# A change to a kernel

A Trainium2 kernel in Tile for eight cores. Each change is traced through the code before it is run; then its result is given, and at the end why.

## The inputs

From the reference program:

~~~python
kernel_name = 'mk_seq_postln_d2_jaxref_r8_e1020f'
~~~

The reference program's inputs, by name, type and shape, before any split over the cores:

~~~text
L0_attn_x: bfloat16 [16, 512, 128]
L0_attn_k1: bfloat16 [16, 128]
L0_attn_k2: bfloat16 [16, 128]
L0_attn_k3: bfloat16 [16, 128]
L0_attn_a1: bfloat16 [16, 64, 1]
L0_attn_a2: bfloat16 [16, 64, 1]
L0_attn_b1: bfloat16 [16, 64, 1]
L0_attn_b2: bfloat16 [16, 64, 1]
L0_attn_c: bfloat16 [16, 64, 1]
L0_attn_value_weight: bfloat16 [16, 128, 64]
L0_attn_output_weight: bfloat16 [16, 128, 64]
L0_ffn_Wr: bfloat16 [128, 8]
L0_ffn_br: bfloat16 [8]
L0_ffn_W1: bfloat16 [8, 128, 256]
L0_ffn_b1: bfloat16 [8, 256]
L0_ffn_W2: bfloat16 [8, 256, 128]
L0_ffn_b2: bfloat16 [8, 128]
L1_attn_Wqkv: bfloat16 [384, 128]
L1_attn_Wout: bfloat16 [128, 128]
L1_attn_Wpos: bfloat16 [16, 4]
L1_attn_coeffs: bfloat16 [4, 101]
L1_ffn_gate_w: bfloat16 [8, 128]
L1_ffn_shared_gate: bfloat16 [256, 128]
L1_ffn_shared_up: bfloat16 [256, 128]
L1_ffn_shared_down: bfloat16 [128, 256]
L1_ffn_r_gate: bfloat16 [8, 256, 128]
L1_ffn_r_up: bfloat16 [8, 256, 128]
L1_ffn_r_down: bfloat16 [8, 128, 256]
~~~

## The kernel

This version passes the check below. Parts that the changes do not touch are left out, as marked.

~~~python
import numpy as np
import concourse.bass as bass
from concourse import mybir
BF = mybir.dt.bfloat16
FH = mybir.dt.float16
F32 = mybir.dt.float32
ACT = mybir.ActivationFunctionType
OP = mybir.AluOpType
AX = mybir.AxisListType
def input_shard_spec():
    c8 = ("core_a", "core_b", "hbm")
    return {
# ... lines 13 to 18 left out
    }
def _pos_matrix():
    proto = np.linspace(0.0, 1.0, 64).astype(np.float32)
    d = np.abs(np.arange(-511, 513))
    d[-1] = 511
    rel = d.astype(np.float32) / np.float32(511)
    idx = np.clip(np.round(rel * np.float32(63)).astype(np.int64), 0, 63)
    m = np.zeros((64, 1024), np.float32)
    for t in range(64):
        k = idx - t
        m[t] = np.where(k >= 0, proto[np.maximum(k, 0)], 0.0)
    return m.astype(np.float16)
def kernel(tc, ins, outs):
    nc = tc.nc
# ... lines 33 to 39 stand in the diff
        tc.tile_pool(name="dr", bufs=1, space=bass.MemoryType.DRAM) as drp,
    ):
        def const(shape, dt, name):
            return cst.tile(shape, dt, name=name, tag=name)
        def work(shape, dt, name, bufs=2):
            return wrk.tile(shape, dt, name=name, tag=name, bufs=bufs)
        def pw(shape, dt, name):
            return ps.tile(shape, dt, name=name, tag="w", bufs=2)
        def pq(shape, dt, name):
            return ps.tile(shape, dt, name=name, tag="qk", bufs=2)
        def py(shape, dt, name):
            return ps.tile(shape, dt, name=name, tag="y", bufs=1)
        def pv(shape, dt, name):
            return ps.tile(shape, dt, name=name, tag="pv", bufs=1)
        class Stream:
            def __init__(self, name, big, y):
                self.n, self.big, self.y = name, big, y
                self.p = pq if big else pw
            def w(self, shape, dt, name, bufs=1):
                return wrk.tile(shape, dt, name=name, tag=name + self.n, bufs=bufs)
        ident = const([128, 128], BF, "ident")
        iotf = wrk.tile([128, 512], F32, name="iotf", tag="th", bufs=2)
        tri = const([128, 512], BF, "tri")
        identh = const([128, 128], FH, "identh")
        ones1 = const([128, 128], BF, "ones1")
        iw = const([128, 4, 8], F32, "iw")
        pcol = const([128, 1], F32, "pcol")
        mhalf = const([128, 4], F32, "mhalf")
        cblk = const([128, 2], FH, "cblk")
        warm = const([128, 1], F32, "warm")
        b1p = const([128, 256], BF, "b1p")
        b2 = const([128, 128], BF, "b2")
        qz = [const([128, 16, 256], BF, f"qz{i}") for i in range(2)]
        va = [const([128, 4, 16, 9], BF, f"va{i}") for i in range(2)]
        def consts():
            G.memset(ident[:], 1.0)
            G.affine_select(out=ident[:], in_=ident[:], pattern=[[-1, 128]], compare_op=OP.is_equal, fill=0.0, base=0, channel_multiplier=1)
            G.iota(iotf[:], [[1, 512]], base=0, channel_multiplier=0, allow_small_or_imprecise_dtypes=True)
            G.memset(tri[:], 1.0)
            G.affine_select(out=tri[:], in_=tri[:], pattern=[[1, 512]], compare_op=OP.is_ge, fill=0.0, base=0, channel_multiplier=-1)
            G.iota(iw[:], [[0, 4], [-1, 8]], base=8, channel_multiplier=0, allow_small_or_imprecise_dtypes=True)
# ... lines 81 to 90 left out
        xb = [const([128, 4, 128], BF, f"x{b}") for b in range(2)]
# ... lines 92 to 102 left out
        def first_loads():
# ... lines 104 to 106 left out
            Q.dma_start(out=vw[:], in_=ins["L0_attn_value_weight"].rearrange("h w a -> w h a"))
            for i in range(3):
                Q.dma_start(out=kraw[16 * i : 16 * i + 16, :], in_=ins[f"L0_attn_k{i + 1}"][:, :])
            Q.dma_start(out=xb[1][:], in_=xin[1].rearrange("(t p) w -> p t w", p=128))
            Q.dma_start(out=owr[:], in_=ins["L0_attn_output_weight"].rearrange("h w a -> w h a"))
        def small_loads():
            G.dma_start(out=cf[:], in_=ins["L1_attn_coeffs"][:, 0:64])
            G.dma_start(out=wpT[:], in_=ins["L1_attn_Wpos"].rearrange("h f -> f h"), allow_slow_non_contiguous=True)
            G.dma_start(out=pm[:], in_=posm[:, :])
            G.dma_start(out=wr[:], in_=ins["L0_ffn_Wr"][:, :])
            G.dma_start(out=br[:], in_=ins["L0_ffn_br"][None, :])
            G.dma_start(out=b1r, in_=ins["L0_ffn_b1"][:, :])
            G.dma_start(out=b2[0:8, :], in_=ins["L0_ffn_b2"][:, :])
        w1 = const([128, 8, 128, 2], BF, "w1")
        w2 = const([128, 8, 2, 128], BF, "w2")
# ... lines 122 to 127 left out
        def load_w():
            Q.dma_start(out=w1[:], in_=ins["L0_ffn_W1"].rearrange("e d (p c) -> d e p c", c=2))
            Q.dma_start(out=w2[:], in_=ins["L0_ffn_W2"].rearrange("e (p c) d -> p e c d", c=2))
            Q.dma_start(out=wqr[:], in_=ins["L1_attn_Wqkv"].rearrange("(k p) d -> p k d", p=128))
            Q.dma_start(out=wor[:], in_=ins["L1_attn_Wout"][:, :])
            Q.dma_start(out=gwr[:], in_=ins["L1_ffn_gate_w"][:, :])
        def load_ffn1():
            Q.dma_start(out=graw[:, 0:8], in_=ins["L1_ffn_r_gate"].rearrange("e (p c) h -> p e c h", c=2))
            Q.dma_start(out=graw[:, 8], in_=ins["L1_ffn_shared_gate"].rearrange("(p c) h -> p c h", c=2))
            Q.dma_start(out=uraw[:, 0:8], in_=ins["L1_ffn_r_up"].rearrange("e (p c) h -> p e c h", c=2))
            Q.dma_start(out=uraw[:, 8], in_=ins["L1_ffn_shared_up"].rearrange("(p c) h -> p c h", c=2))
            Q.dma_start(out=draw[:, 0:8], in_=ins["L1_ffn_r_down"].rearrange("e h (p c) -> h e p c", c=2))
            Q.dma_start(out=draw[:, 8], in_=ins["L1_ffn_shared_down"].rearrange("h (p c) -> h p c", c=2))
        def evac(dst, src, eng):
            if eng is S:
                S.copy(dst, src)
            else:
                eng.tensor_copy(dst, src)
        def transposes(dst, srcs, ncol, eng=V, scale=None):
# ... lines 147 to 153 stand in the diff
                    S.activation(dst[:, i : i + m, :], p[:, 0:m, :], ACT.Copy, scale=scale)
                else:
                    evac(dst[:, i : i + m, :], p[:, 0:m, :], eng)
                yield
        kT = const([128, 48], BF, "kT")
        owT = const([128, 8, 128], BF, "owT")
        def prep_ow():
            v = wrk.tile([128, 64, 16], BF, name="owp", tag="sl", bufs=2)
            G.tensor_copy(v[:], owr[:].rearrange("w h a -> w a h"))
            return transposes(owT, [v[:, 8 * k : 8 * k + 8, :].rearrange("p a h -> p (a h)") for k in range(8)], 128, S)
        eb = const([128, 16, 896], BF, "eb")
        fdr = drp.tile([16, 1024], BF, name="fdr")
        def prep_pos():
            wps = pw([64, 16], F32, "wps")
            T.matmul(wps[:], lhsT=cf[:], rhs=wpT[:], start=True, stop=True)
            wc = const([64, 16], FH, "wc")
            V.tensor_copy(wc[:], wps[:])
            fsb = wrk.tile([16, 1024], BF, name="fsb", tag="hr", bufs=1)
            for i in range(2):
                fps = pw([16, 512], F32, "fps")
                T.matmul(fps[:], lhsT=wc[:], rhs=pm[:, 512 * i : 512 * i + 512], start=True, stop=True)
                S.activation(fsb[:, 512 * i : 512 * i + 512], fps[:], ACT.Exp)
            Q.dma_start(out=fdr[:], in_=fsb[:])
        def load_eb():
            for h in range(16):
                a = fdr[h, 0:1023]
                src = bass.AP(a.tensor, a.offset, [[1, 128], [1, 896]])
                Q.dma_start(out=eb[:, h, :], in_=src)
# ... lines 182 to 193 stand in the diff
        gT = const([128, 18, 128], BF, "gT")
        uT = const([128, 18, 128], BF, "uT")
        dT = const([128, 18, 128], BF, "dT")
        def prep_ffn1():
# ... lines 198 to 215 stand in the diff
                e = eng[t % len(eng)]
                if e is S:
# ... lines 218 to 227 stand in the diff
        vst = [wrk.tile([128, 4, 64, 16], BF, name=f"vs{b}", tag=("xm", "vs1")[b], bufs=1) for b in range(2)]
        vs = [[vst[b][:, t] for t in range(4)] for b in range(2)]
        x0T = [const([128, 512], BF, f"x0T{b}") for b in range(2)]
        x2T = [const([128, 512], FH, f"x2T{b}") for b in range(2)]
# ... lines 232 to 238 stand in the diff
                T.matmul(z[:, t, :], lhsT=xT[:, 128 * t : 128 * t + 128], rhs=kT[:], start=True, stop=True)
            V.tensor_copy(zs[b][:, :, 0:16], z[:, :, 0:16])
            V.tensor_scalar(zs[b][:, :, 16:48], z[:, :, 16:48], 20.0, -20.0, OP.min, OP.max)
            V.tensor_tensor(zc[b][:, 1], zs[b][:, :, 16:32], zs[b][:, :, 32:48], OP.subtract)
            yield
        def l0v(c, b, engines):
            xT = x0T[b]
            for t in range(4):
                p = c.p([128, 16, 64], F32, "vp")
                for h in (0, 8):
                    T.matmul(p[:, h : h + 8, :], lhsT=xT[:, 128 * t : 128 * t + 128], rhs=vw[:, h : h + 8, :], start=True, stop=True)
                evac(vs[b][t], p[:].rearrange("p h a -> p a h"), engines[t])
                yield
        zc = [const([128, 2, 4, 16], F32, f"zc{b}") for b in range(2)]
        cr = [const([128, 2, 4, 16], BF, f"cr{b}") for b in range(2)]
        p2c = const([128, 4, 8, 2], F32, "p2c")
        def l0c(b, gv):
            z = zs[b][:, :, 0:16].rearrange("p t (r h) -> p t r h", h=2)
            for t in range(4):
                V.tensor_tensor(zc[b][:, 0, t].rearrange("p (r h) -> p r h", h=2), z[:, t], gv[:, 0, t], OP.add)
# ... lines 259 to 262 left out
            S.activation(cr[b][:], zc[b][:], ACT.Exp)
        class L0b:
            def __init__(self, b, y):
                self.b = b
                tag, n = (("msk", 1), ("pr", 6))[b]
                if b == 0:
                    cva = wrk.tile([128, 4, 64, 16], BF, name="cv", tag=tag, bufs=n)
                    self.cvs = [cva[:, t] for t in range(4)]
                else:
                    self.cvs = [wrk.tile([128, 64, 16], BF, name=f"cv{t}", tag=tag, bufs=n)[:] for t in range(4)]
                self.yf, self.o, self.p = y, {}, {}
            def den(self):
                c = cr[self.b]
                self.dp = pw([128, 4, 16], F32, "den")
# ... lines 277 to 281 left out
            def recip(self):
# ... lines 283 to 290 left out
                for u in range(4):
                    for j in range(2):
                        T.matmul(rdp[:, 128 * u : 128 * u + 128], lhsT=rdr[:, j, u].rearrange("p a h -> p (a h)"), rhs=ident[:], start=(j == 0), stop=(j == 1))
                self.rden = work([128, 512], F32, "rden")
                S.copy(self.rden[:], rdp[:])
            def cv(self, t):
                V.tensor_tensor(self.cvs[t], vs[self.b][t], cr[self.b][:, 0, t : t + 1, :].to_broadcast([128, 64, 16]), OP.mult)
            def rv(self, t, eng):
                eng.tensor_tensor(vs[self.b][t], vs[self.b][t], cr[self.b][:, 1, t : t + 1, :].to_broadcast([128, 64, 16]), OP.mult)
            def res(self):
                self.y = self.yf([128, 4, 128], F32, "y0")
                for t in range(4):
                    T.matmul(self.y[:, t, :], lhsT=x0T[self.b][:, 128 * t : 128 * t + 128], rhs=ident[:], start=(t == 0), stop=False, skip_group_check=True)
            def cum(self, k):
                self.p[k] = p = pq([128, 2, 512], F32, "cum")
                for j in range(2):
                    kk = 2 * k + j
                    for t in range(4):
                        T.matmul(p[:, j, 128 * t : 512], lhsT=self.cvs[t][:, 8 * kk : 8 * kk + 8, :], rhs=tri[:, 0 : 512 - 128 * t],
                                 start=(t == 0), stop=False, skip_group_check=True)
                    for t in range(4):
                        T.matmul(p[:, j, 128 * t : 128 * t + 128], lhsT=vs[self.b][t][:, 8 * kk : 8 * kk + 8, :], rhs=ident[:],
                                 start=False, stop=(t == 3), skip_group_check=True)
            def omul(self, k):
                self.o[k] = o = work([128, 2, 512], BF, "o0", bufs=3)
                V.tensor_tensor(o[:], self.p[k][:], self.rden[:].unsqueeze(1).to_broadcast([128, 2, 512]), OP.mult)
            def ymm(self, k):
                for j in range(2):
                    for t in range(4):
                        T.matmul(self.y[:, t, :], lhsT=self.o[k][:, j, 128 * t : 128 * t + 128], rhs=owT[:, 2 * k + j, :],
                                 start=False, stop=(2 * k + j == 7), skip_group_check=True)
        def argmax8(c, l, nt):
            mx = c.w([128, 4], F32, "mx")
            V.tensor_reduce(mx[:, 0:nt], l[:, 0:nt, :], AX.X, OP.max)
            eq = c.w([128, 4, 8], F32, "eq")
            V.tensor_tensor(eq[:, 0:nt], l[:, 0:nt], mx[:, 0:nt].unsqueeze(2).to_broadcast([128, nt, 8]), OP.is_equal)
            V.tensor_tensor(eq[:, 0:nt], eq[:, 0:nt], iw[:, 0:nt], OP.mult)
            m2 = c.w([128, 4], FH, "m2")
            V.tensor_reduce(m2[:, 0:nt], eq[:, 0:nt], AX.X, OP.max)
            return mx, m2
        def bcast_T(c, col, nt, name):
            p = c.p([128, 512], F32, name)
# ... lines 333 to 527 stand in the diff
            ev_ = work([128, 8, 256], BF, "ev", bufs=2)
            with tc.collective(replica_groups=[list(range(8))], shared_outs=[ev_[:]], sems=1) as cc:
                (recv,) = cc.sems
                cc.remote_dma_broadcast_einops(ev_[:], fin[:, 0:nt].rearrange("p t w -> p (t w)"), remote_sem=recv, repeat="R p f -> S p R f")
                cc.wait_inc(recv, 16, acquire=[ev_[:]])
            o = out.rearrange("(r b) (t p) w -> b t p r w", b=2, p=128)[b]
            e = ev_[:].rearrange("p r (t w) -> t p r w", t=nt)
            pending.extend((o[t0 + t], e[t]) for t in range(nt))
        def flush(engines):
            for i, (o, e) in enumerate(pending):
                engines[i % len(engines)].dma_start(out=o, in_=e)
            pending.clear()
        def drive(main, side, k, drain=True):
            for _ in main:
                for _ in range(k):
                    next(side, None)
            if drain:
                for _ in side:
                    pass
        def run(g):
            for _ in g:
                pass
        def chain(*gs):
            for g in gs:
                yield from g
        x1 = [const([128, 4, 128], FH, f"x1_{b}") for b in range(2)]
        x2 = [const([128, 4, 128], FH, f"x2_{b}") for b in range(2)]
# ... lines 555 to 574 stand in the diff
            T.transpose(abp[:], sraw[:], ident[0:5, 0:5])
            abf = const([128, 5], F32, "abf")
            V.tensor_scalar(abf[:, 0:4:2], abp[:, 0:4:2], float(1.0 / (511.0 * TWOPI)), None, OP.mult)
            V.tensor_scalar(abf[:, 1:4:2], abp[:, 1:4:2], float(1.0 / TWOPI), None, OP.mult)
            small_loads()
            lx = l0x(B, 0)
            sinv = []
            for f in range(2):
                sarg = wrk.tile([128, 512], F32, name="sarg", tag="pr", bufs=6)
                skk = wrk.tile([128, 512], F32, name="skk", tag="pr", bufs=6)
                sv = wrk.tile([128, 512], FH, name="sinv", tag="o0", bufs=3)
                V.tensor_scalar(sarg[:], iotf[:], abf[:, 2 * f : 2 * f + 1], abf[:, 2 * f + 1 : 2 * f + 2], OP.mult, OP.add)
                V.tensor_scalar(skk[:], sarg[:], MAGIC, None, OP.add)
                V.scalar_tensor_tensor(skk[:], skk[:], MAGIC, sarg[:], OP.subtract, OP.subtract)
                S.activation(sv[:], skk[:], ACT.Sin, scale=float(-TWOPI))
                sinv.append(sv)
                if f == 0:
                    next(lx)
                    V.tensor_copy(cblk[0:64, 0:1], abp[0:64, 4:5])
                    V.tensor_copy(cblk[64:128, 1:2], abp[64:128, 4:5])
            S.activation(warm[:], warm[:], ACT.Exp)
            run(transposes(kT[:].rearrange("p (o k) -> p o k", o=1), [kraw[:]], 48))
            lx1 = l0x(B, 1)
            lv = l0v(A, 0, [S, V, S, V])
            next(lv)
            pps = pw([128, 4, 2, 2], F32, "pps")
            for f in range(2):
                for t in range(4):
                    T.matmul(pps[:, t, f, :], lhsT=sinv[f][:, t * 128 : t * 128 + 128], rhs=cblk[:], start=True, stop=True)
# ... lines 604 to 606 left out
            with tc.collective(replica_groups=[list(range(8))], shared_outs=[gat[:]], sems=1) as cc:
                (recv,) = cc.sems
                cc.remote_dma_broadcast_einops(gat[:], mine[:], remote_sem=recv, repeat="R p f -> S p R f")
# ... lines 610 to 612 left out
            next(lx)
            next(lx1)
# ... lines 615 to 621 left out
            b0, b1 = L0b(0, py), L0b(1, pv)
            b0.den()
            b0.cv(0)
            b0.rv(0, G)
            b0.recip()
            b0.cv(1)
            next(lv1)
            next(lv1)
            b0.rv(1, G)
            b0.cv(2)
            b0.cv(3)
            run(ow)
            b0.rv(2, V)
            b0.rv(3, V)
            next(lv1)
            next(lv1)
            b1.den()
            for t in range(2):
                b1.cv(t)
                b1.rv(t, G)
            b0.res()
            b0.cum(0)
# ... lines 644 to 647 left out
            b0.cum(1)
            b0.omul(0)
            b0.ymm(0)
            b1.cv(2)
            b1.rv(2, G)
            b0.cum(2)
            b0.omul(1)
            b1.cv(3)
            b1.rv(3, G)
            b0.ymm(1)
            b1.recip()
            b0.cum(3)
            b0.omul(2)
            b0.ymm(2)
            b1.res()
# ... lines 663 to 669 stand in the diff
                    G.memset(qz[i][:, h : h + 8], 0.0)
        def l0_rest():
            for k in range(1, 4):
# ... lines 673 to 712 stand in the diff
~~~

## The check

Each version is built for the chip and then run in the instruction-level simulator with its race detector on. The run must end, and the outputs must be finite and agree with the reference within bounds. A version can fail by a data race, a semaphore race, a deadlock, NaN or inf, wrong values, a read of memory that it has not written, or a refusal by the build. The simulator fills memory that was never written with NaN and refuses most reads of bytes that still belong to an earlier tile. Tile gives a tile its slot at its first write; tiles of one tag take their slots in the order in which the code first writes them, while other ready work may be reordered; a deadlock over slots is found when the kernel is built.

## Change 1, to the kernel above

~~~diff
--- before.py
+++ after.py
@@ -33,7 +33,7 @@
     out = outs[0]
     V, S, G, T, Q = nc.vector, nc.scalar, nc.gpsimd, nc.tensor, nc.sync
     with (
-        tc.manual_schedule(engines={mybir.EngineType.SP}),
+        tc.manual_schedule(),
         tc.sbuf_pool(name="cst", bufs=1) as cst,
         tc.sbuf_pool(name="wrk", bufs=2) as wrk,
         tc.psum_pool(name="ps", bufs=2) as ps,
@@ -147,7 +147,7 @@
             n = len(srcs)
             for i in range(0, n, 4):
                 m = min(4, n - i)
-                p = pw([128, 4, ncol], BF, "tps")
+                p = pq([128, 4, ncol], BF, "tps")
                 for j in range(m):
                     T.transpose(p[:, j, :], srcs[i + j], ident[0:ncol, 0:ncol])
                 if scale is not None:
@@ -182,12 +182,12 @@
         wT = const([128, 4, 128], BF, "wT")
         gwT = const([128, 8], BF, "gwT")
         def prep_attn1():
-            p = pw([128, 4, 128], BF, "tps")
+            p = pq([128, 4, 128], BF, "tps")
             for j in range(3):
                 T.transpose(p[:, j, :], wqr[:, j, :], ident[:])
             T.transpose(p[:, 3, :], wor[:], ident[:])
             S.copy(wT[:], p[:])
-            p2 = pw([128, 8], BF, "gwp")
+            p2 = pq([128, 8], BF, "gwp")
             T.transpose(p2[:], gwr[:], ident[0:8, 0:8])
             S.copy(gwT[:], p2[:])
             yield
@@ -198,18 +198,28 @@
             yield from transposes(gT, [graw[:, i // 2, i % 2, :] for i in range(18)], 128, S)
             yield from transposes(uT, [uraw[:, i // 2, i % 2, :] for i in range(18)], 128, S)
             yield from transposes(dT, [draw[:, i // 2, :, i % 2] for i in range(18)], 128, scale=0.5)
-        def layernorm(c, s, o, nt, eng):
+        def layernorm(c, s, o, nt, eng, mp=None, run_=False):
             st = c.w([128, 4, 6], F32, "st")
             mv = c.w([128, 4, 2], F32, "mv")
             rs = c.w([128, 4], F32, "rs")
             nm = c.w([128, 4], F32, "nm")
+            ve = c.w([128, 4], F32, "ve")
             for t in range(nt):
                 V.bn_stats(st[:, t, :], s[:, t, :])
+                if t % 2:
+                    yield
             for t in range(nt):
                 V.bn_aggr(mv[:, t, :], st[:, t, :])
-            ve = c.w([128, 4], F32, "ve")
-            V.tensor_scalar(ve[:, 0:nt], mv[:, 0:nt, 1], 1e-5, None, OP.add)
+            if mp is None:
+                V.tensor_scalar(ve[:, 0:nt], mv[:, 0:nt, 1], 1e-5, None, OP.add)
+            else:
+                V.tensor_tensor(ve[:, 0:nt], mv[:, 0:nt, 1], mp[1][:, 0:nt], OP.mult)
+                V.tensor_scalar(ve[:, 0:nt], ve[:, 0:nt], 1e-5, None, OP.add)
             G.tensor_tensor(rs[:, 0:nt], ve[:, 0:nt], mhalf[:, 0:nt], OP.pow)
+            yield
+            yield
+            if mp is not None:
+                V.tensor_tensor(rs[:, 0:nt], rs[:, 0:nt], mp[0][:, 0:nt], OP.mult)
             if S in eng:
                 V.scalar_tensor_tensor(nm[:, 0:nt], mv[:, 0:nt, 0], -1.0, rs[:, 0:nt], OP.mult, OP.mult)
             for t in range(nt):
@@ -218,10 +228,13 @@
                     S.activation(o[:, t, :], s[:, t, :], ACT.Identity, scale=rs[:, t : t + 1], bias=nm[:, t : t + 1])
                 else:
                     e.tensor_scalar(o[:, t, :], s[:, t, :], mv[:, t, 0:1], rs[:, t : t + 1], OP.subtract, OP.mult)
+                if t % 2:
+                    yield
         def transpose_x(c, dst, src, idn, dt, nt=4, eng=V):
             p = c.p([128, 4, 128], dt, "xtp")
             for t in range(nt):
                 T.transpose(p[:, t, :], src[:, t, :], idn[:])
+            yield
             evac(dst[:, 0 : 128 * nt].rearrange("p (t n) -> p t n", t=nt), p[:, 0:nt, :], eng)
         def xt_tile(c, name, dt):
             return wrk.tile([128, 512], dt, name=name, tag="xT" + c.n, bufs=2)
@@ -232,7 +245,7 @@
         zs = [const([128, 4, 48], F32, f"zs{b}") for b in range(2)]
         def l0x(c, b):
             xT = x0T[b]
-            transpose_x(c, xT, xb[b], ident, BF, eng=S if b == 0 else V)
+            run(transpose_x(c, xT, xb[b], ident, BF, eng=S if b == 0 else V))
             yield
             z = c.p([128, 4, 48], F32, "z")
             for t in range(4):
@@ -333,195 +346,258 @@
             for t in range(nt):
                 T.matmul(p[:, 128 * t : 128 * t + 128], lhsT=col[:, t : t + 1].to_broadcast([128, 128]), rhs=identh[:], start=True, stop=True)
             return p
-        def ffn0(c, b, x1, x2, ln):
+        GX = (1, 4, 6)
+        GH = (2, 6)
+        def ffn0(c, b, x1, x2, ln, e1):
             xT = xt_tile(c, "x1T", FH)
-            transpose_x(c, xT, x1, identh, FH)
+            yield from transpose_x(c, xT, x1, identh, FH, eng=e1)
+            yield
             l = c.p([128, 4, 8], F32, "l0")
             for t in range(4):
                 T.matmul(l[:, t, :], lhsT=xT[:, 128 * t : 128 * t + 128], rhs=wr[:], start=True, stop=False)
                 T.matmul(l[:, t, :], lhsT=ones1[0:1, :], rhs=br[:], start=False, stop=True)
+            yield
             mx, m2 = argmax8(c, l, 4)
             d = c.w([128, 4, 8], F32, "ld")
             V.tensor_tensor(d[:], l[:], mx[:].unsqueeze(2).to_broadcast([128, 4, 8]), OP.subtract)
             S.activation(d[:], d[:], ACT.Exp)
             yield
             ip = bcast_T(c, m2, 4, "idp")
+            yield
             idx = work([128, 512], FH, "idx")
-            V.tensor_copy(idx[:], ip[:])
-            yield
+            evac(idx[:], ip[:], e1)
+            dn = c.w([128, 4], F32, "dn")
+            V.tensor_reduce(dn[:], d[:], AX.X, OP.add)
+            mp = c.w([128, 4], F32, "mp")
+            V.reciprocal(mp[:], dn[:])
+            mq = c.w([128, 4], F32, "mq")
+            V.tensor_tensor(mq[:], mp[:], mp[:], OP.mult)
+            yield
+            dg = work([128, 4, 128], FH, "dg", bufs=1)
             m = wrk.tile([128, 8, 512], FH, name="msk", tag="msk", bufs=1)
             xm = wrk.tile([128, 8, 512], FH, name="xm", tag="xm", bufs=1)
-            for e in (6, 7, 0, 1, 2, 3, 4, 5):
-                V.tensor_scalar(m[:, e, :], idx[:], float(8 - e), None, OP.is_equal)
-                (G if e > 5 else V).tensor_tensor(xm[:, e, :], xT[:], m[:, e, :], OP.mult)
-                if e % 4 == 1:
-                    yield
             ohT = work([128, 512], BF, "ohT", bufs=1)
-            V.tensor_scalar(ohT[:], idx[:], pcol[:], None, OP.is_equal)
-            mp = c.w([128, 4], F32, "mp")
-            V.tensor_reduce(mp[:], d[:], AX.X, OP.add)
-            V.reciprocal(mp[:], mp[:])
-            yield
             h = work([128, 2, 512], BF, "h0", bufs=1)
             pc = [c.p([128, 512], F32, "hp") for _ in range(2)]
-            for e in (0, 1, 2, 3, 4, 5, 6, 7):
+            def hp(e):
                 for i in range(2):
                     T.matmul(pc[i][:], lhsT=w1[:, e, :, i], rhs=xm[:, e, :], start=(e == 0), stop=False)
-                if e % 2:
-                    yield
+            for e in GX:
+                V.tensor_scalar(m[:, e, :], idx[:], float(8 - e), None, OP.is_equal)
+                G.tensor_tensor(xm[:, e, :], xT[:], m[:, e, :], OP.mult)
+            order = [e for e in range(8) if e not in GX]
+            late = {2: GX[0:1], 4: GX[1:2]}
+            for n, e in enumerate(order):
+                V.tensor_scalar(m[:, e, :], idx[:], float(8 - e), None, OP.is_equal)
+                V.tensor_tensor(xm[:, e, :], xT[:], m[:, e, :], OP.mult)
+                if n:
+                    hp(order[n - 1])
+                for g in late.get(n, ()):
+                    hp(g)
+                if n < 4:
+                    S.activation(dg[:, n, :], identh[:], ACT.Copy, scale=dn[:, n : n + 1])
+                yield
+            V.tensor_scalar(ohT[:], idx[:], pcol[:], None, OP.is_equal)
+            hp(order[-1])
+            hp(GX[2])
             for i in range(2):
                 T.matmul(pc[i][:], lhsT=b1p[:].rearrange("k (p c) -> k p c", c=2)[:, :, i], rhs=ohT[:], start=False, stop=True)
-                if i == 0 and c.big:
+            yield
+            y = c.y([128, 4, 128], F32, "y1")
+            for t in range(4):
+                T.matmul(y[:, t, :], lhsT=ohT[:, 128 * t : 128 * t + 128], rhs=b2[:], start=(t == 0), stop=False, skip_group_check=True)
+                T.matmul(y[:, t, :], lhsT=dg[:, t, :], rhs=x1[:, t, :], start=False, stop=False, skip_group_check=True)
+            for i in range(2):
+                if i == 0 and e1 is S:
                     S.activation(h[:, i, :], pc[i][:], ACT.Relu)
                 else:
                     V.tensor_scalar(h[:, i, :], pc[i][:], 0.0, None, OP.max)
             yield
-            y = c.y([128, 4, 128], F32, "y1")
-            for t in range(4):
-                T.matmul(y[:, t, :], lhsT=ohT[:, 128 * t : 128 * t + 128], rhs=b2[:], start=(t == 0), stop=False, skip_group_check=True)
-            for e in (0, 1, 2, 6, 3, 4, 5, 7):
-                hm = work([128, 2, 512], BF, "hmg" if e > 5 else "hm", bufs=2)
-                (G if e > 5 else V).tensor_tensor(hm[:], h[:], m[:, e : e + 1, :].to_broadcast([128, 2, 512]), OP.mult)
+            yield from select_out(y, h, m, lambda e, i: w2[:, e, i, :], 4)
+            yield
+            yield from layernorm(c, y, x2, 4, ln, (mp, mq))
+            yield
+        def select_out(y, h, m, w, nt):
+            n = 128 * nt
+            order = [e for e in range(8) if e not in GH] + list(GH)
+            hms = {}
+            def hm_(e):
+                hms[e] = work([128, 2, 512], BF, "hmg" if e in GH else "hm", bufs=2)
+                (G if e in GH else V).tensor_tensor(hms[e][:, :, 0:n], h[:, :, 0:n], m[:, e : e + 1, 0:n].to_broadcast([128, 2, n]), OP.mult)
+            def ym_(e, last):
                 for i in range(2):
-                    for t in range(4):
-                        T.matmul(y[:, t, :], lhsT=hm[:, i, 128 * t : 128 * t + 128], rhs=w2[:, e, i, :],
-                                 start=False, stop=(e == 7 and i == 1), skip_group_check=True)
-                yield
-            s = work([128, 4, 128], F32, "s", bufs=1)
-            for t in range(4):
-                V.scalar_tensor_tensor(s[:, t, :], y[:, t, :], mp[:, t : t + 1], x1[:, t, :], OP.mult, OP.add)
-            layernorm(c, s, x2, 4, ln)
-            yield
+                    for t in range(nt):
+                        T.matmul(y[:, t, :], lhsT=hms[e][:, i, 128 * t : 128 * t + 128], rhs=w(e, i),
+                                 start=False, stop=(last and i == 1), skip_group_check=True)
+            for e in GH:
+                hm_(e)
+            for k, e in enumerate(order):
+                if e not in GH:
+                    hm_(e)
+                if k:
+                    ym_(order[k - 1], False)
+                yield
+            ym_(order[-1], True)
         def qkv(c, b, x2, res, e1):
             xT = x2T[b]
-            transpose_x(c, xT, x2, identh, FH, eng=e1)
+            yield from transpose_x(c, xT, x2, identh, FH, eng=e1)
+            yield
             xR = xt_tile(c, "x2R", FH)
             V.tensor_copy(xR[:].rearrange("p (t n) -> p t n", t=4), xT[:].rearrange("p (t n) -> p t n", t=4)[:, :, ::-1])
             qT = work([128, 512], BF, "qT")
             kT_ = work([128, 512], BF, "kT_")
-            yield
             p = c.p([128, 512], F32, "qp")
             T.matmul(p[:], lhsT=wT[:, 0, :], rhs=xT[:], start=True, stop=True)
+            yield
             evac(qT[:], p[:], V)
             p = c.p([128, 512], F32, "qp")
             T.matmul(p[:], lhsT=wT[:, 1, :], rhs=xR[:], start=True, stop=True)
+            res.extend((qT, kT_, va[b]))
+            yield
             evac(kT_[:], p[:], e1)
-            yield
             p = c.p([128, 4, 128], F32, "vp1")
             for t in range(4):
                 T.matmul(p[:, t, :], lhsT=xR[:, 128 * t : 128 * t + 128], rhs=wT[:, 2, :], start=True, stop=True)
+            yield
             evac(va[b][:, :, :, 0:8], p[:].rearrange("p t (h d) -> p t h d", h=16), e1)
-            res.extend((qT, kT_, va[b]))
             yield
         def load_qz(qh, qT):
             for h in range(16):
                 Q.dma_start(out=qz[qh][8 * h : 8 * h + 8, h, :], in_=qT[8 * h : 8 * h + 8, 256 * qh : 256 * qh + 256])
         SC = float(8.0 ** -0.5)
-        cnt = [0]
         ready = set()
-        def attn(b, r, o1):
-            qT, kT_, va = r
-            for qh in range(2):
-                acc = pv([128, 2, 16, 9], F32, "acc")
-                first = True
-                for gp in range(2):
-                    for k in range(2):
-                        h0 = 8 * gp + 4 * k
-                        for jt in range(4):
-                            s = pq([128, 4, 256], F32, "sc")
-                            for i in (0, 2):
-                                T.matmul(s[:, i : i + 2, :], lhsT=kT_[:, 128 * jt : 128 * jt + 128],
-                                         rhs=qz[qh][:, h0 + i : h0 + i + 2, :], start=True, stop=True)
-                            pr = work([128, 4, 256], BF, "pr", bufs=6)
-                            S.activation(pr[:], s[:], ACT.Exp, scale=SC)
-                            off = 384 - 128 * jt + 256 * qh
-                            ebv = eb[:, h0 : h0 + 4, off : off + 256]
-                            eng = G if cnt[0] % 4 == 3 else V
-                            cnt[0] += 1
-                            prv = pr[:]
-                            eng.tensor_tensor(prv, prv, ebv, OP.mult)
-                            for i in range(4):
-                                for it in range(2):
-                                    T.matmul(acc[:, it, h0 + i, :], lhsT=pr[:, i, 128 * it : 128 * it + 128], rhs=va[:, jt, h0 + i, :],
-                                             start=first, stop=(jt == 3), skip_group_check=True)
-                                    first = False
-                            yield
+        units = [(b, qh, h0, jt) for b in range(2) for qh in range(2) for h0 in (0, 4, 8, 12) for jt in range(4)]
+        sc, pr, acc = {}, {}, {}
+        r = [[], []]
+        def u_scores(n):
+            b, qh, h0, jt = units[n]
+            sc[n] = pq([128, 4, 256], F32, "sc")
+            for i in (0, 2):
+                T.matmul(sc[n][:, i : i + 2, :], lhsT=r[b][1][:, 128 * jt : 128 * jt + 128],
+                         rhs=qz[qh][:, h0 + i : h0 + i + 2, :], start=True, stop=True)
+        def u_exp(n):
+            pr[n] = work([128, 4, 256], BF, "pr", bufs=6)
+            S.activation(pr[n][:], sc.pop(n)[:], ACT.Exp, scale=SC)
+        def on_pool(n):
+            return n % 4 == 2
+        def u_bias(n):
+            b, qh, h0, jt = units[n]
+            off = 384 - 128 * jt + 256 * qh
+            (G if on_pool(n) else V).tensor_tensor(pr[n][:], pr[n][:], eb[:, h0 : h0 + 4, off : off + 256], OP.mult)
+        def u_values(n):
+            b, qh, h0, jt = units[n]
+            if n % 16 == 0:
+                acc[0] = pv([128, 2, 16, 9], F32, "acc")
+            a, p = acc[0], pr.pop(n)
+            for i in range(4):
+                for it in range(2):
+                    T.matmul(a[:, it, h0 + i, :], lhsT=p[:, i, 128 * it : 128 * it + 128], rhs=r[b][2][:, jt, h0 + i, :],
+                             start=(n % 16 == 0 and i == 0 and it == 0), stop=(jt == 3), skip_group_check=True)
+            if n % 16 == 15:
                 rc = work([128, 2, 16], F32, "rc")
-                V.reciprocal(rc[:], acc[:, :, :, 8])
-                V.tensor_tensor(o1[:, 2 * qh : 2 * qh + 2, :].rearrange("p t (h d) -> p t h d", h=16), acc[:, :, :, 0:8],
+                V.reciprocal(rc[:], a[:, :, :, 8])
+                V.tensor_tensor(o1[b][:, 2 * qh : 2 * qh + 2, :].rearrange("p t (h d) -> p t h d", h=16), a[:, :, :, 0:8],
                                 rc[:].unsqueeze(3).to_broadcast([128, 2, 16, 8]), OP.mult)
                 ready.add((b, qh))
-        def proj(c, b, o1, x3, t0, nt, eng):
+        def proj(c, b, o1, x3, t0, nt, eng, e1):
             oT = xt_tile(c, "oT", BF)
-            transpose_x(c, oT, o1[:, t0 : t0 + nt], ident, BF, nt)
+            yield from transpose_x(c, oT, o1[:, t0 : t0 + nt], ident, BF, nt, e1)
+            yield
             p = c.y([128, 4, 128], F32, "yp")
             for t in range(nt):
                 T.matmul(p[:, t, :], lhsT=oT[:, 128 * t : 128 * t + 128], rhs=wT[:, 3, :], start=True, stop=False)
                 T.matmul(p[:, t, :], lhsT=x2T[b][:, 128 * (t0 + t) : 128 * (t0 + t) + 128], rhs=identh[:], start=False, stop=True)
-            layernorm(c, p, x3[:, t0 : t0 + nt], nt, eng)
-            yield
-        def ffn1(c, x3, fin, t0, nt, eng):
+            yield
+            yield from layernorm(c, p, x3[:, t0 : t0 + nt], nt, eng)
+            yield
+        def ffn1(c, x3, fin, t0, nt, eng, e1):
             n = 128 * nt
             x3v = x3[:, t0 : t0 + nt]
             xT = xt_tile(c, "x3T", FH)
-            transpose_x(c, xT, x3v, identh, FH, nt)
+            yield from transpose_x(c, xT, x3v, identh, FH, nt, e1)
+            yield
             l = c.p([128, 4, 8], F32, "l1")
             for t in range(nt):
                 T.matmul(l[:, t, :], lhsT=xT[:, 128 * t : 128 * t + 128], rhs=gwT[:], start=True, stop=True)
+            yield
             mx, m2 = argmax8(c, l, nt)
             sg = c.w([128, 4], F32, "sg")
             S.activation(sg[:, 0:nt], mx[:, 0:nt], ACT.Tanh, scale=0.5)
             sgh = c.w([128, 4], FH, "sgh")
             V.tensor_scalar(sgh[:, 0:nt], sg[:, 0:nt], 0.5, 0.5, OP.mult, OP.add)
+            y = c.y([128, 4, 128], F32, "y2")
+            for t in range(nt):
+                T.matmul(y[:, t, :], lhsT=xT[:, 128 * t : 128 * t + 128], rhs=identh[:], start=(t == 0), stop=False, skip_group_check=True)
             yield
             ip = bcast_T(c, m2, nt, "idp")
+            sp = bcast_T(c, sgh, nt, "scp")
+            yield
             idx = work([128, 512], FH, "idx")
-            V.tensor_copy(idx[:, 0:n], ip[:, 0:n])
-            sp = bcast_T(c, sgh, nt, "scp")
+            evac(idx[:, 0:n], ip[:, 0:n], e1)
             xsT = xt_tile(c, "xsT", FH)
             V.tensor_tensor(xsT[:, 0:n], xT[:, 0:n], sp[:, 0:n], OP.mult)
             m = wrk.tile([128, 8, 512], FH, name="msk", tag="msk", bufs=1)
             xm = wrk.tile([128, 8, 512], FH, name="xm", tag="xm", bufs=1)
             yield
-            y = c.y([128, 4, 128], F32, "y2")
-            for t in range(nt):
-                T.matmul(y[:, t, :], lhsT=xT[:, 128 * t : 128 * t + 128], rhs=identh[:], start=(t == 0), stop=False, skip_group_check=True)
-            def swiglu(ci, pairs, h):
-                gp = c.p([128, 512], F32, "gp")
-                up = c.p([128, 512], F32, "up")
-                for i, (e, xx) in enumerate(pairs):
-                    st, sp_ = i == 0, i == len(pairs) - 1
-                    T.matmul(gp[:, 0:n], lhsT=gT[:, 2 * e + ci, :], rhs=xx, start=st, stop=sp_)
-                    T.matmul(up[:, 0:n], lhsT=uT[:, 2 * e + ci, :], rhs=xx, start=st, stop=sp_)
-                th = work([128, 512], F32, "th")
-                S.activation(th[:, 0:n], gp[:, 0:n], ACT.Tanh, scale=0.5)
-                sl = work([128, 512], F32, "sl")
-                V.scalar_tensor_tensor(sl[:, 0:n], th[:, 0:n], 1.0, gp[:, 0:n], OP.add, OP.mult)
-                V.tensor_tensor(h[:, ci, 0:n], sl[:, 0:n], up[:, 0:n], OP.mult)
+            class Glu:
+                def __init__(self, ci, h):
+                    self.ci, self.h = ci, h
+                    self.g = c.p([128, 512], F32, "gp")
+                    self.u = c.p([128, 512], F32, "up")
+                def mm(self, e, xx, first, last):
+                    T.matmul(self.g[:, 0:n], lhsT=gT[:, 2 * e + self.ci, :], rhs=xx, start=first, stop=last)
+                    T.matmul(self.u[:, 0:n], lhsT=uT[:, 2 * e + self.ci, :], rhs=xx, start=first, stop=last)
+                def act(self):
+                    self.th = work([128, 512], F32, "th")
+                    S.activation(self.th[:, 0:n], self.g[:, 0:n], ACT.Tanh, scale=0.5)
+                def mul(self):
+                    sl = work([128, 512], F32, "sl")
+                    V.scalar_tensor_tensor(sl[:, 0:n], self.th[:, 0:n], 1.0, self.g[:, 0:n], OP.add, OP.mult)
+                    V.tensor_tensor(self.h[:, self.ci, 0:n], sl[:, 0:n], self.u[:, 0:n], OP.mult)
+            def mask(e, eng):
+                V.tensor_scalar(m[:, e, 0:n], idx[:, 0:n], float(8 - e), None, OP.is_equal)
+                eng.tensor_tensor(xm[:, e, 0:n], xsT[:, 0:n], m[:, e, 0:n], OP.mult)
             hs = work([128, 2, 512], BF, "h0", bufs=1)
+            hr = work([128, 2, 512], BF, "hr", bufs=1)
+            g = Glu(0, hs)
+            g.mm(8, xT[:, 0:n], True, True)
+            for e in GX:
+                mask(e, G)
+            yield
+            g.act()
+            mask(0, V)
+            yield
+            g.mul()
+            yield
+            g = Glu(1, hs)
+            g.mm(8, xT[:, 0:n], True, True)
+            mask(2, V)
+            yield
+            g.act()
+            mask(3, V)
+            yield
+            g.mul()
+            yield
+            order = [e for e in range(8) if e not in GX] + list(GX)
             for ci in range(2):
-                swiglu(ci, [(8, xT[:, 0:n])], hs)
-                for e in range(4 * ci, 4 * ci + 4):
-                    V.tensor_scalar(m[:, e, 0:n], idx[:, 0:n], float(8 - e), None, OP.is_equal)
-                    (G if e % 4 == 3 else V).tensor_tensor(xm[:, e, 0:n], xsT[:, 0:n], m[:, e, 0:n], OP.mult)
-                yield
-            for ci in range(2):
-                for t in range(nt):
-                    T.matmul(y[:, t, :], lhsT=hs[:, ci, 128 * t : 128 * t + 128], rhs=dT[:, 16 + ci, :],
-                             start=False, stop=False, skip_group_check=True)
-            hr = work([128, 2, 512], BF, "hr", bufs=1)
-            for ci in range(2):
-                swiglu(ci, [(e, xm[:, e, 0:n]) for e in range(8)], hr)
-                yield
-            for e in (0, 1, 2, 6, 3, 4, 5, 7):
-                hm = work([128, 2, 512], BF, "hmg" if e > 5 else "hm", bufs=2)
-                (G if e > 5 and nt == 4 else V).tensor_tensor(hm[:, :, 0:n], hr[:, :, 0:n], m[:, e : e + 1, 0:n].to_broadcast([128, 2, n]), OP.mult)
-                for ci in range(2):
-                    for t in range(nt):
-                        T.matmul(y[:, t, :], lhsT=hm[:, ci, 128 * t : 128 * t + 128], rhs=dT[:, 2 * e + ci, :],
-                                 start=False, stop=(e == 7 and ci == 1), skip_group_check=True)
-                yield
-            layernorm(c, y, fin, nt, eng)
+                g = Glu(ci, hr)
+                for k, e in enumerate(order):
+                    g.mm(e, xm[:, e, 0:n], k == 0, k == 7)
+                    if ci == 0 and k in (0, 1):
+                        mask((5, 7)[k], V)
+                    if ci == 0 and k in (2, 4):
+                        for t in range(nt):
+                            T.matmul(y[:, t, :], lhsT=hs[:, k // 4, 128 * t : 128 * t + 128], rhs=dT[:, 16 + k // 4, :],
+                                     start=False, stop=False, skip_group_check=True)
+                    if k % 2:
+                        yield
+                g.act()
+                yield
+                g.mul()
+                yield
+            yield from select_out(y, hr, m, lambda e, i: dT[:, 2 * e + i, :], nt)
+            yield
+            yield from layernorm(c, y, fin, nt, eng)
             yield
         pending = []
         def send(b, fin, t0, nt):
@@ -555,20 +631,20 @@
         x3 = [const([128, 4, 128], FH, f"x3_{b}") for b in range(2)]
         o1 = [const([128, 4, 128], BF, f"o1_{b}") for b in range(2)]
         fin = [const([128, 4, 128], BF, f"fin{i}") for i in range(4)]
-        A = Stream("a", True, py)
+        A = Stream("a", True, pv)
         B = Stream("b", False, pv)
         C = Stream("b", False, py)
-        def tail(c, b, f, t0, nt, e1, e2):
-            while (b, t0 // 2) not in ready:
-                yield
-            yield from proj(c, b, o1[b], x3[b], t0, nt, e1)
-            yield from ffn1(c, x3[b], fin[f], t0, nt, e2)
-            send(b, fin[f], t0, nt)
+        F = Stream("a", False, py)
+        def tail(c, b, f, t0, nt, eng, e1):
+            while any((b, (t0 + t) // 2) not in ready for t in range(nt)):
+                yield
+            yield from proj(c, b, o1[b], x3[b], t0, nt, eng, e1)
+            yield from ffn1(c, x3[b], fin[f], t0, nt, eng, e1)
+            for t in range(0, nt, 2):
+                send(b, fin[f][:, t : t + 2], t0 + t, 2)
         MAGIC = 12582912.0
         TWOPI = 2 * np.pi
-        ET = mybir.EngineType
-        r0, r1 = [], []
-        with tc.manual_schedule(engines={ET.PE, ET.DVE, ET.Activation, ET.Pool, ET.SP}):
+        if True:
             first_loads()
             consts()
             abp = pw([128, 5], BF, "abp")
@@ -663,7 +739,7 @@
             b1.cum(0)
             b0.omul(3)
             b0.ymm(3)
-            layernorm(A, b0.y, x1[0], 4, [V])
+            ln0 = layernorm(F, b0.y, x1[0], 4, [S])
             for i in range(2):
                 G.memset(va[i][:, :, :, 8:9], 1.0)
                 for h in (0, 8):
@@ -673,40 +749,50 @@
                 b1.cum(k)
                 yield
                 b1.omul(k - 1)
+                yield
                 b1.ymm(k - 1)
                 yield
             b1.omul(3)
+            yield
             b1.ymm(3)
             yield
-            layernorm(B, b1.y, x1[1], 4, [S])
-            yield
-        side = chain(l0_rest(), prep_attn1(), prep_ffn1())
-        drive(ffn0(A, 0, x1[0], x2[0], [V]), side, 1, False)
-        drive(qkv(A, 0, x2[0], r0, S), side, 1, False)
-        side = chain(side, ffn0(C, 1, x1[1], x2[1], [V]), qkv(C, 1, x2[1], r1, V), tail(C, 0, 0, 0, 2, [V], [V]))
+            yield from layernorm(B, b1.y, x1[1], 4, [S])
+            yield
+        side = chain(prep_attn1(), l0_rest(), prep_ffn1())
+        drive(chain(ln0, ffn0(F, 0, x1[0], x2[0], [S], S), qkv(F, 0, x2[0], r[0], S)), side, 1, False)
         for qh in range(2):
-            load_qz(qh, r0[0])
-        q1 = False
-        for n, _ in enumerate(attn(0, r0, o1[0])):
+            load_qz(qh, r[0][0])
+        side = chain(side, ffn0(C, 1, x1[1], x2[1], [V], S), qkv(C, 1, x2[1], r[1], V), tail(C, 0, 0, 0, 4, [V], S))
+        side2 = tail(C, 1, 1, 0, 2, [V], V)
+        u_scores(0)
+        q1 = 0
+        for n in range(len(units) + 3):
+            if n + 1 == 32:
+                while len(r[1]) < 3 or q1 < 1:
+                    next(side)
+                    if r[1] and q1 == 0:
+                        load_qz(0, r[1][0])
+                        q1 = 1
+                next(side)
+                load_qz(1, r[1][0])
+            if n + 1 < len(units):
+                u_scores(n + 1)
+            if n < len(units):
+                u_exp(n)
+                if on_pool(n):
+                    u_bias(n)
+            if 1 <= n <= len(units) and not on_pool(n - 1):
+                u_bias(n - 1)
             next(side, None)
-            if n % 4 == 3:
+            if n % 2:
                 next(side, None)
-            if r1 and not q1 and n >= 16:
-                load_qz(0, r1[0])
-                q1 = True
-        while not r1:
-            next(side)
-        if not q1:
-            load_qz(0, r1[0])
-        load_qz(1, r1[0])
-        side = chain(side, tail(C, 0, 1, 2, 2, [V], [V]), tail(C, 1, 2, 0, 2, [V], [V]))
-        for n, _ in enumerate(attn(1, r1, o1[1])):
-            next(side, None)
-            if n % 2 == 1:
-                next(side, None)
-            if n >= 16:
+            if n >= 16 and r[1] and q1 == 0:
+                load_qz(0, r[1][0])
+                q1 = 1
+            if n >= 3:
+                u_values(n - 3)
+            if n > 48:
                 flush([Q])
         run(side)
-        flush([Q])
-        run(tail(A, 1, 3, 2, 2, [V], [V]))
+        drive(tail(A, 1, 2, 2, 2, [S], S), side2, 1)
         flush([Q, S])
~~~

### Trace

1. Hunks in order.
- `tc.manual_schedule()` now names no engine list, and the inner `with tc.manual_schedule(engines={...})` becomes `if True:`.
- `transposes` and `prep_attn1` move from tag "w" to tag "qk".
- `layernorm`, `transpose_x`, `qkv` and `proj` become finer generators. `layernorm` gains `mp`.
- `ffn0` gets `dg`, tag "dg", bufs=1, and interleaves masks with matmuls. `select_out` is new.
- Attention becomes `u_scores`, `u_exp`, `u_bias`, `u_values` over 64 units, with tags "qk", "pr" and "pv".
- `ffn1` gets class `Glu`.
- Streams: A takes `pv`; F is new, tag suffix "a", using `pw` and `py`. `tail` gets `e1` and sends two tiles at a time.
- The end becomes `drive(tail(A, 1, 2, 2, 2, [S], S), side2, 1)`, where it used to run a single tail alone.

2. PSUM space. "w" has 2 slots, "qk" has 2 slots of `[128, 4, 256]` F32 = 4096 bytes = 2 banks, "y" and "pv" have one each. With one bank for each "w" slot that is 2 + 4 + 1 + 1 = 8. The moved BF transposes of `[128, 4, 128]` are 1 KiB and fit a "qk" slot. No growth.

3. Does `prep_attn1` block on "qk"? On entry `b1.cum(0)` holds one slot until `b1.omul(0)` in `l0_rest`. `p` takes the other, and `S.copy(wT[:], p[:])` frees it; `p2` then takes the freed slot, and `S.copy(gwT[:], p2[:])` frees it for `cum(1)`. `omul(0)` frees the first before `cum(2)`. At most two are live at a time.

4. Is "y" held across `ln0` and F's `ffn0`? `b0.y` is last read by the last normalise of `ln0`, which the chain puts before `y = c.y([128, 4, 128], F32, "y1")`. On the side, `b1.y` is in "pv" and ends with `layernorm(B, b1.y, ...)`. Main has 6 steps of `ln0`, 29 of `ffn0` and 6 of `qkv`, 41 in all; the side needs about 34. So "pv" is free before `acc` is first written at n=3.

5. New algebra in `ffn0`. `dn` is the softmax sum and `mp = 1/dn`. The `y` group adds `dn * x1` by `T.matmul(y[:, t, :], lhsT=dg[:, t, :], rhs=x1[:, t, :], ...)`, so `y = dn * (x1 + mp * f)`. Variance scaled by `mq = mp*mp`, and `rs` multiplied by `mp`, restore the old normalisation, epsilon included. `dg[:, 0..3]` is written for n = 0..3 in the `order` loop, `order` being (0, 2, 3, 5, 7), before the matmuls. All four columns exist. The expert matmuls: `hp(0)` at n=1; `hp(2)` and `hp(1)` at n=2; `hp(3)` at n=3; `hp(5)` and `hp(4)` at n=4; then 7 and 6. Eight in all, with e == 0 the first. Right.

6. Attention by hand. n=0: `u_scores(0)` is already out, then `u_scores(1)`, `u_exp(0)`. n=1: `u_scores(2)` needs the slot of unit 0, whose last reader `u_exp(0)` is already issued. At n=3, `u_values(0)` takes `acc[0]`. "pr" holds units n-3 to n, four of six slots. At n=66, `u_values(63)` is last. `acc` rotates at n%16 == 15, where V reads it before the next group's first matmul.

7. Second batch. `res.extend(...)` now precedes the evacuation of `kT_`. Could `u_scores(32)` read an unwritten `kT_`? At n=31 the `while` ends no earlier than the extend, and the following `next(side)` issues `evac(kT_[:], p[:], e1)` ahead of `u_scores(32)`. `va[1]` is evacuated a step later and is first read at n=35. `load_qz(1, r[1][0])` comes after `u_scores(31)`, emitted at n=30. Closed.

8. Is "w" oversubscribed in `ffn1`? `ip` and `sp` are two tiles, both read in the next step; then `g` and `u`, freed by `g.mul()` before the next `Glu`. Two at most for one stream.

9. Final drive. A's tail is main, and `side2 = tail(C, 1, 1, 0, 2, [V], V)` is advanced nowhere else in the printed code, so both start from their first line. Each main step is followed by one `next(side)`. `ready` holds (1, 0) and (1, 1) by then, so neither tail idles; both run the same `proj` and `ffn1` with nt=2, in lockstep with A first. What do they share? "y": A uses "pv", C uses "py". PSUM work: A uses "qk", C uses "w". `c.w` and `xt_tile` tags carry "a" or "b". `idx`, `th`, `sl` have bufs=2.

10. But `m = wrk.tile([128, 8, 512], FH, name="msk", tag="msk", bufs=1)` and `xm` with tag "xm", bufs=1, carry no stream suffix; neither do `hs` ("h0", bufs=1) and `hr` ("hr", bufs=1). Is one slot enough for two tails in lockstep? A reaches `for e in GX: mask(e, G)` and V writes A's `m[:, 1]`, which takes the only "msk" slot. A yields. C then takes its matching step: `mask(1, G)` issues `V.tensor_scalar(m[:, 1, 0:n], idx...)` for C's own `m`, its first write, in need of the "msk" slot.

11. When does A free it? A's `m` is last read in `select_out`, by `hm_(e)` on V and G for all eight experts. That is after six steps of shared-expert work and ten steps of routed matmuls, so those V instructions (`hms[0]`, `hms[1]` and on), as well as A's own `mask(0, V)`, stand later in V's program order than C's blocked write.

12. Could V's instructions be reordered around it? `tc.manual_schedule()` keeps the written order; the previous version named PE, DVE, Activation, Pool and SP in the inner block, and this one names no subset. VectorE's own queue is strict FIFO by the Trainium skill's TensorE page. C's write waits for A's release, and A's release waits for V instructions behind C's write. That is a cycle on one engine, on every run. Even under freer ordering, `xm`, `h0` and `hr` ask for the same single slots.

13. Did the previous code escape this? It ran C tails in a chain and A's tail alone by `run(tail(A, 1, 3, 2, 2, ...))`, so each single-slot tile was retired before the next was written. The overlap comes with the new `drive`.

14. Operand legality in brief: `dg` and `x1` are both FH; G touches only SBUF in `mask`, `select_out` and `u_bias`; the V instructions in `Glu.mul` have one PSUM input each. Nothing here precedes the slot cycle.

15. Weighing. Algebra, attention order and PSUM slots hold. The certain fault is the single "msk" slot wanted by two interleaved tails, followed by the same on "xm", "h0" and "hr". The forecast is a slot deadlock, met while the kernel is built.

Verdict before the run: it deadlocks (chance of passing: 7 in 100).

### Result

The version deadlocked.

~~~text
concourse.bass_interp.DeadlockException: Deadlock detected!
Tile gp_2679 (needed by I-2681, InstMatmult from kernel.py::548) is waiting for a slot of tag 'qk' of pool 'ps' (bufs=2); all of that tag's slots are held by gp_2643, up_2644.
Tile msk_2639 (needed by I-2659, InstTensorScalarPtr from kernel.py::558) is waiting for a slot of tag 'msk' (without tag= or offset=, a tile's tag is its name) of pool 'wrk' (bufs=1); all of that tag's slots are held by msk_2633.
If the tiles on a line above must be live at the same time, raise bufs= for their tag or give some of them another tag.
Core 0, ins I-2660, InstTensorTensor from kernel.py::559 deadlocked waiting for instruction I-2659, InstTensorScalarPtr from kernel.py::558 to complete in instruction I-2660
Core 0, ins I-2661, InstTensorScalarPtr from kernel.py::558 deadlocked waiting for instruction I-2659, InstTensorScalarPtr from kernel.py::558 to start in instruction I-2661
Core 0, ins I-2662, InstTensorTensor from kernel.py::559 deadlocked waiting for instruction I-2661, InstTensorScalarPtr from kernel.py::558 to complete in instruction I-2662
Core 0, ins I-2662, InstTensorTensor from kernel.py::559 deadlocked waiting for instruction I-2660, InstTensorTensor from kernel.py::559 to start in instruction I-2662
Core 0, ins I-2663, InstTensorScalarPtr from kernel.py::558 deadlocked waiting for instruction I-2661, InstTensorScalarPtr from kernel.py::558 to start in instruction I-2663
Core 0, ins I-2664, InstTensorTensor from kernel.py::559 deadlocked waiting for instruction I-2662, InstTensorTensor from kernel.py::559 to start in instruction I-2664
Core 0, ins I-2671, InstTensorScalarPtr from /
~~~

## Trying a fix

Steps 10 to 12 found it: `msk_2639` is C's mask tile, `msk_2633` is A's, and I-2659 is C's blocked VectorE write. `gp_2679` only follows. Because "xm", "h0" and "hr" would block next, `side2` needs separate bytes: idle "vs1" and "o0" add no SBUF.

~~~diff
--- before.py
+++ after.py
@@ -511,5 +511,5 @@
             yield from layernorm(c, p, x3[:, t0 : t0 + nt], nt, eng)
             yield
-        def ffn1(c, x3, fin, t0, nt, eng, e1):
+        def ffn1(c, x3, fin, t0, nt, eng, e1, alt=False):
             n = 128 * nt
             x3v = x3[:, t0 : t0 + nt]
@@ -537,6 +537,10 @@
             xsT = xt_tile(c, "xsT", FH)
             V.tensor_tensor(xsT[:, 0:n], xT[:, 0:n], sp[:, 0:n], OP.mult)
-            m = wrk.tile([128, 8, 512], FH, name="msk", tag="msk", bufs=1)
-            xm = wrk.tile([128, 8, 512], FH, name="xm", tag="xm", bufs=1)
+            if alt:
+                mxm = wrk.tile([128, 2, 8, 256], FH, name="mxm", tag="vs1", bufs=1)
+                m, xm = mxm[:, 0], mxm[:, 1]
+            else:
+                m = wrk.tile([128, 8, 512], FH, name="msk", tag="msk", bufs=1)
+                xm = wrk.tile([128, 8, 512], FH, name="xm", tag="xm", bufs=1)
             yield
             class Glu:
@@ -558,6 +562,6 @@
                 V.tensor_scalar(m[:, e, 0:n], idx[:, 0:n], float(8 - e), None, OP.is_equal)
                 eng.tensor_tensor(xm[:, e, 0:n], xsT[:, 0:n], m[:, e, 0:n], OP.mult)
-            hs = work([128, 2, 512], BF, "h0", bufs=1)
-            hr = work([128, 2, 512], BF, "hr", bufs=1)
+            hs = work([128, 2, 512], BF, "o0" if alt else "h0", bufs=3 if alt else 1)
+            hr = work([128, 2, 512], BF, "o0" if alt else "hr", bufs=3 if alt else 1)
             g = Glu(0, hs)
             g.mm(8, xT[:, 0:n], True, True)
@@ -636,9 +640,9 @@
         C = Stream("b", False, py)
         F = Stream("a", False, py)
-        def tail(c, b, f, t0, nt, eng, e1):
+        def tail(c, b, f, t0, nt, eng, e1, alt=False):
             while any((b, (t0 + t) // 2) not in ready for t in range(nt)):
                 yield
             yield from proj(c, b, o1[b], x3[b], t0, nt, eng, e1)
-            yield from ffn1(c, x3[b], fin[f], t0, nt, eng, e1)
+            yield from ffn1(c, x3[b], fin[f], t0, nt, eng, e1, alt)
             for t in range(0, nt, 2):
                 send(b, fin[f][:, t : t + 2], t0 + t, 2)
@@ -764,5 +768,5 @@
             load_qz(qh, r[0][0])
         side = chain(side, ffn0(C, 1, x1[1], x2[1], [V], S), qkv(C, 1, x2[1], r[1], V), tail(C, 0, 0, 0, 4, [V], S))
-        side2 = tail(C, 1, 1, 0, 2, [V], V)
+        side2 = tail(C, 1, 1, 0, 2, [V], V, True)
         u_scores(0)
         q1 = 0
@@ -795,4 +799,5 @@
                 flush([Q])
         run(side)
+        flush([Q])
         drive(tail(A, 1, 2, 2, 2, [S], S), side2, 1)
         flush([Q, S])
~~~

Mask and masked input of C fill 8 KiB, exactly the old "vs1" slot; `hs` and `hr` take two of three "o0" slots. Pairs "th", "sl", "idx" and "hm" alternate safely. C's "hmg" writes wait for A's last matmuls, which need nothing behind them on Pool. The added `flush([Q])` empties both "ev" slots before two more sends. Values past the deadlock are untested, which is the main risk. Chance of passing: 82 in 100.

The patched version passed the check.

The pass confirms that separate bytes for `side2`'s four tiles break the slot cycle; the patched version was not run on a chip. It cures the fault and keeps both tails interleaved. The added `flush([Q])` was not tested alone, so its need is not proven. What it gives up is one tile code for all tails. "hmg" still serves both tails with two slots, so C's Pool multiplies wait for A's matmuls, without a cycle.

## Why change 1 failed

The rule is the message's own: while all slots of a tag are held, the next tile waits for one to be released. It becomes a cycle when that tile's first write precedes, on an engine kept in written order, the reads that would release the slot or work that those reads depend on. Before the change, `run(tail(A, 1, 3, 2, 2, [V], [V]))` came after every C tail, so each single-slot tile was read for the last time before the next was written.

On a chip. The build stops while the instructions are being ordered, so no program exists and nothing reaches a chip.

The trace in hindsight. The verdict before the run was right. Steps 10 to 12 decided it: one "msk" slot, and C's write ahead of A's releasing reads on V. Step 11 is false in "ten steps of routed matmuls": each `ci` yields four times in the expert loop, once after `g.act()` and once after `g.mul()`, so twelve; the cycle is unaffected. Step 7 is false in saying that the `next(side)` at n=31 issues `evac(kT_[:], p[:], e1)`: counted by the printed yields, that copy is already issued at n=22, so the order it wants before `u_scores(32)` still holds. Step 12's "`tc.manual_schedule()` keeps the written order" was not shown by the code, but the message's "to start" waits bear it out for V. Its remark on freer ordering was not run. Nor were step 15's further waits on "xm", "h0" and "hr" seen by themselves, since the patched version moves all four tiles at once. The printed message shows 'qk' instead, a consequence that step 8 did not foresee.

To carry over. When a change interleaves two generators that used to run one after the other, list every tag that both use and count the tiles live at once against `bufs`. Where a tile must wait for a slot, check whether its first write precedes, on an engine kept in written order, the reads that would release the slot or anything those reads depend on.
